# A change to a kernel

A Trainium2 kernel in raw Bass. Each change is traced through the code before it is run; then its result is given, and at the end why.

## The inputs

From the reference program:

~~~python
kernel_name = 'mk_decoder_preln_d4_seqx_r8_3357f6'
~~~

The reference program's inputs, by name, type and shape:

~~~text
x: float32 [8, 128, 128]
ctx_1024: float32 [8, 128, 128]
mask_BxSxS2_bf0: bool [8, 128, 128]
L0_attn_Wq: float32 [128, 1024]
L0_attn_Wkv: float32 [128, 64]
L0_attn_null_kv: float32 [64]
L0_attn_Wout: float32 [1024, 128]
L0_xattn_Wk: float32 [128, 128]
L0_xattn_bk: float32 [128]
L0_xattn_Wq: float32 [128, 128]
L0_xattn_bq: float32 [128]
L0_xattn_Wv: float32 [128, 128]
L0_xattn_bv: float32 [128]
L0_xattn_W1: float32 [128, 512]
L0_xattn_b1: float32 [512]
L0_xattn_W2: float32 [512, 128]
L0_xattn_b2: float32 [128]
L0_ffn_w_gate: float32 [512, 128]
L0_ffn_w_up: float32 [512, 128]
L0_ffn_w_down: float32 [128, 512]
L1_attn_in_proj_w: float32 [644, 128]
L1_attn_conv_w: float32 [384, 4]
L1_attn_conv_b: float32 [384]
L1_attn_init_states: float32 [4, 64, 64]
L1_attn_dt_bias: float32 [4]
L1_attn_A_log: float32 [4]
L1_attn_D: float32 [4]
L1_attn_norm_w: float32 [256]
L1_attn_out_proj_w: float32 [128, 256]
L1_xattn_wq_w: float32 [128, 128]
L1_xattn_wq_b: float32 [128]
L1_xattn_wk_w: float32 [128, 128]
L1_xattn_wk_b: float32 [128]
L1_xattn_wv_w: float32 [128, 128]
L1_xattn_wv_b: float32 [128]
L1_xattn_wo_w: float32 [128, 128]
L1_xattn_wo_b: float32 [128]
L1_ffn_router_scale: float32 [128]
L1_ffn_router_w: float32 [128, 8]
L1_ffn_gating_w: float32 [8, 2, 256, 128]
L1_ffn_linear_w: float32 [8, 256, 128]
L1_ffn_per_expert_scale: float32 [8]
L2_attn_Wq: float32 [128, 768]
L2_attn_Wk: float32 [128, 768]
L2_attn_Wv: float32 [128, 1536]
L2_attn_Wg: float32 [128, 1536]
L2_attn_Wo: float32 [1536, 128]
L2_attn_conv_q: float32 [768, 4]
L2_attn_conv_k: float32 [768, 4]
L2_attn_conv_v: float32 [1536, 4]
L2_attn_Wgk: float32 [128, 12]
L2_attn_Wb: float32 [128, 12]
L2_attn_b_b: float32 [12]
L2_attn_A_log: float32 [12]
L2_attn_dt_bias: float32 [12]
L2_attn_g_norm_weight: float32 [128]
L2_xattn_w_q: float32 [128, 128]
L2_xattn_b_q: float32 [128]
L2_xattn_w_k: float32 [128, 128]
L2_xattn_b_k: float32 [128]
L2_xattn_w_v: float32 [128, 128]
L2_xattn_b_v: float32 [128]
L2_xattn_w_o: float32 [128, 128]
L2_xattn_b_o: float32 [128]
L2_ffn_router_w: float32 [64, 128]
L2_ffn_correction_bias: float32 [64]
L2_ffn_up_w: float32 [64, 128, 64]
L2_ffn_down_w: float32 [64, 64, 128]
L2_ffn_shared_up_w: float32 [128, 256]
L2_ffn_shared_down_w: float32 [256, 128]
L3_attn_w_r: float32 [128, 128]
L3_attn_w_k: float32 [128, 128]
L3_attn_w_v: float32 [128, 128]
L3_attn_w_g: float32 [128, 128]
L3_attn_w_o: float32 [128, 128]
L3_attn_time_maa_k: float32 [128]
L3_attn_time_maa_v: float32 [128]
L3_attn_time_maa_r: float32 [128]
L3_attn_time_maa_g: float32 [128]
L3_attn_time_decay: float32 [16]
L3_attn_time_faaaa: float32 [16]
L3_attn_ln_g: float32 [128]
L3_attn_ln_b: float32 [128]
L3_xattn_Wq: float32 [128, 128]
L3_xattn_Wk: float32 [128, 128]
L3_xattn_Wv: float32 [128, 128]
L3_xattn_Wo: float32 [128, 128]
L3_ffn_W1: float32 [8, 128, 512]
L3_ffn_b1: float32 [8, 512]
L3_ffn_W2: float32 [8, 512, 128]
L3_ffn_b2: float32 [8, 128]
L3_ffn_Wr: float32 [128, 8]
L3_ffn_br: float32 [8]
~~~

## The kernel

This version passes the check below. Parts that the changes do not touch are left out, as marked.

~~~python
import numpy as np
import concourse.bass as bass
from concourse import mybir
F32 = mybir.dt.float32
BF16 = mybir.dt.bfloat16
U8 = mybir.dt.uint8
ALU = mybir.AluOpType
ACT = mybir.ActivationFunctionType
X = mybir.AxisListType.X
B, T, D = 8, 128, 128
H, HD = 16, 8
TOK = B * T
HALF = 512
# ... lines 14 to 21 left out
def pipeline(engine, step, per, lag, units=None):
# ... lines 23 to 31 left out
def has_unit(i, r, back, per, units=None):
    units = B // 2 * per if units is None else units
    return not isinstance(i, int) or 0 <= per * i + r - back < units
class Stage:
# ... lines 36 to 43 left out
    def sb(self, name, shape, dtype=F32):
        return self.nc.alloc_sbuf_tensor(f"{self.name}_{name}", shape, dtype)
    def sem(self, name):
        return self.nc.alloc_semaphore(f"{self.name}_{name}")
class Pack:
    def __init__(self, tile, places, loaded):
        self.tile, self.places, self.loaded = tile, places, loaded
    def __getitem__(self, name):
        at, rows, cols = self.places[name]
# ... lines 53 to 55 left out
def bc(ap, axis, n):
    a = ap.unsqueeze(axis)
    shape = list(a.shape)
    shape[axis] = n
    return a.to_broadcast(shape)
def rows_of(ap, n):
    return ap.rearrange("p (a b) -> p a b", a=n)
def layer_norm(nc, g, st, loads, awaited):
    norm = Norm(nc, g, st, name="first_")
# ... lines 65 to 91 left out
def turn_context(nc, g, loads):
    with Stage(nc, "context") as st:
        ctx = st.sb("ctx", [T, B, D])
        loaded, turned = st.sem("loaded"), st.sem("turned")
# ... lines 96 to 132 left out
class Norm:
    def __init__(self, nc, g, st, ahead=False, name="norm_"):
        self.nc, self.g = nc, g
        name = "ahead_" if ahead else name
        (self.var_ready, self.rstd_ready, self.h_ready, self.turned, self.hT_kept) = (
            st.sem(name + s) for s in ("var_ready", "rstd_ready", "h_ready", "turned", "hT_kept"))
        self.stats, self.moments, self.var, self.rstd, self.power = g.norm_scratch
        self.rooted, self.scaled, self.kept = 0, 0, 0
# ... lines 141 to 144 left out
    def take_moments(self, dve, half, eps=1e-5):
# ... lines 146 to 156 left out
    def invert(self, pool, half):
        if half < self.rooted:
            return
        b = slice(4 * half, 4 * half + 4)
        pool.wait_ge(self.var_ready, half + 1 - self.rooted)
        self.nc.gpsimd.tensor_tensor(self.rstd[:, b], self.var[:, b], self.power[:, b], ALU.pow).then_inc(self.rstd_ready, 1)
# ... lines 163 to 171 left out
    def turn(self, pe, half, bank):
        if half < self.kept:
            return
        for j in range(4):
            if half >= self.scaled:
                pe.wait_ge(self.h_ready, 4 * (half - self.scaled) + j + 1)
            last = self.nc.tensor.transpose(bank[:, j * T:(j + 1) * T], self.g.h[:, 4 * half + j, :], self.g.ident)
        last.then_inc(self.turned, 1)
# ... lines 180 to 182 left out
    def keep(self, act, half, bank):
        if half < self.kept:
            return
        self.await_turned(act, half)
        self.nc.scalar.activation(self.g.hT[:, half * HALF:(half + 1) * HALF], bank[:], ACT.Copy).then_inc(self.hT_kept, 1)
# ... lines 188 to 190 left out
def multi_query_attention(nc, g, w, st):
    NH, DH, Q = 16, 64, 4
    UNITS = B * NH // Q
    SCALE = DH ** -0.5
    W = T + 2
    norm, ahead = Norm(nc, g, st), Norm(nc, g, st, ahead=True)
    qT, kvT, kv = st.sb("qT", [128, NH // 2, TOK]), st.sb("kvT", [128, B, W]), st.sb("kv", [T, B, DH])
    causal, null_wide = st.sb("causal", [T, W], BF16), st.sb("null_wide", [128, T])
    top, shift, sums, inv = (st.sb(s, [T, 4, Q]) for s in ("top", "shift", "sums", "inv"))
    p, pT, oT = st.sb("p", [T, 4, Q, W]), st.sb("pT", [T, 3, Q * T]), st.sb("oT", [128, 4, 2 * T])
    (made, kept_act, kept_dve, null_ready, null_done, scored, shifted, exped, inverted, normed, turned, pT_kept_act,
     pT_kept_dve, mixed, oT_kept, projected, added) = (
        st.sem(s) for s in ("made", "kept_act", "kept_dve", "null_ready", "null_done", "scored", "shifted", "exped",
                            "inverted", "normed", "turned", "pT_kept_act", "pT_kept_dve", "mixed", "oT_kept",
                            "projected", "added"))
    bank = g.bank
    tps, oT_bank, out_bank = bank[6], bank[7][:, 0:2 * T], bank[7][:, 2 * T:3 * T]
# ... lines 208 to 213 left out
    def part(i):
# ... lines 215 to 222 left out
    def queries(i):
        j, half = (Q0.index(i), 0) if i in Q0 else (Q1.index(i), 1)
        return qT[:, j, half * HALF:(half + 1) * HALF]
    def keys(half):
# ... lines 227 to 230 left out
    with nc.Block() as block:
# ... lines 232 to 252 left out
        def _(pe):
# ... lines 254 to 267 left out
            def scores(s):
# ... lines 269 to 281 left out
                for a in range(2):
                    nc.tensor.matmul(bank[k + a][:, 0:2 * W], g.ident_bf[:], bc(causal[:], 1, 2), start=True, stop=False,
                                     skip_group_check=True)
                for j in range(2):
                    for a in range(2):
                        last = nc.tensor.matmul(bank[k + a][:, j * W:(j + 1) * W],
                                                qT[64 * a:64 * a + 64, 2 * q + j, n * T:(n + 1) * T],
                                                kvT[64 * a:64 * a + 64, n, :], start=False, stop=True,
                                                skip_group_check=True)
                last.then_inc(scored, 1)
            def turn(m):
                pe.wait_ge(normed, m + 1)
                if m >= 1:
                    await_pT(pe, m - 1)
                for i in range(Q):
                    last = nc.tensor.transpose(tps[:, i * T:(i + 1) * T], p[:, m % 4, i, 0:T], g.ident)
                last.then_inc(turned, 1)
            def mix(m):
# ... lines 300 to 308 left out
            def project(h):
                pe.wait_ge(oT_kept, min(2 * h + 3, UNITS))
                if h >= 1:
                    pe.wait_ge(added, h)
                for m in (2 * h, 2 * h + 1):
                    for j in range(2):
                        pair = 2 * (m % 4) + j
                        last = nc.tensor.matmul(out_bank, oT[:, m % 4, j * T:(j + 1) * T],
                                                w["wout"][:, pair * D:(pair + 1) * D],
                                                start=(m % 2 == 0 and j == 0), stop=(m % 2 == 1 and j == 1))
                last.then_inc(projected, 1)
# ... lines 320 to 357 left out
        def _(act):
# ... lines 359 to 364 left out
            def weigh(s):
                act.wait_ge(shifted, s + 1)
                if s >= 4:
                    act.wait_ge(turned, s - 3)
                k = 2 * (s % 3)
                for a in range(2):
                    for j in range(2):
                        i = 2 * a + j
                        last = nc.scalar.activation(p[:, s % 4, i, 0:T + 1], bank[k + a][:, j * W:j * W + T + 1], ACT.Exp,
                                                    bias=shift[:, s % 4, i:i + 1], scale=SCALE,
                                                    accum_out=sums[:, s % 4, i:i + 1])
                last.then_inc(exped, 1)
# ... lines 377 to 401 left out
        def _(dve):
# ... lines 403 to 408 left out
            def keep_values(i, half):
                dve.wait_ge(made, MADE.index(i) + 1)
                nc.vector.tensor_tensor(kv[:, 4 * half:4 * half + 4, :], rows_of(part(i)[:, 0:4 * DH], 4),
                                        bc(w["null_row"][:, 0:DH], 1, 4), ALU.subtract).then_inc(kept_dve, 1)
            def find_shift(s):
# ... lines 414 to 416 left out
                nc.vector.tensor_scalar(shift[:, s % 4, :], top[:, s % 4, :], -SCALE, None, ALU.mult).then_inc(shifted, 1)
            def invert(m):
                dve.wait_ge(exped, m + 1)
                nc.vector.reciprocal(inv[:, m % 4, :], sums[:, m % 4, :]).then_inc(inverted, 1)
            def keep_turned(m):
                dve.wait_ge(turned, m + 1)
                if m >= 3:
                    dve.wait_ge(mixed, m - 2)
                nc.vector.tensor_copy(pT[:, m % 3, :], tps[:]).then_inc(pT_kept_dve, 1)
            def keep_mixed(m):
                dve.wait_ge(mixed, m + 1)
                if m >= 4:
                    dve.wait_ge(projected, (m - 4) // 2 + 1)
                nc.vector.tensor_copy(oT[:, m % 4, :], oT_bank).then_inc(oT_kept, 1)
            def add(h):
                dve.wait_ge(projected, h + 1)
                nc.vector.tensor_tensor(g.x[:, h // 2, :], g.x[:, h // 2, :], out_bank, ALU.add).then_inc(added, 1)
# ... lines 434 to 443 left out
            keep_values(VAL0, 0)
# ... lines 445 to 448 left out
            invert(0)
            keep_keys(KV1, 1)
            keep_queries(Q1[1])
            keep_queries(Q1[3])
            invert(1)
            keep_queries(Q1[5])
            keep_queries(Q1[7])
            keep_values(VAL1, 1)
            for s in range(2, UNITS + 6):
                if s % 2 == 1 and 0 <= s - 7:
                    add((s - 7) // 2)
                if s % 2 == 0 and 0 <= s - 3 < UNITS:
                    keep_turned(s - 3)
                if s < UNITS:
                    find_shift(s)
                if 2 <= s - 1 < UNITS:
                    invert(s - 1)
                if 0 <= s - 4 < UNITS:
                    keep_mixed(s - 4)
                if s == 24:
                    dve.drain()
                    ahead.take_moments(dve, 0)
                if s == 29:
                    dve.wait_ge(norm.turned, 2)
# ... lines 473 to 505 stand in the diff
            start_loads(sp, st.loads, [])
        @block.gpsimd
        def _(pool):
            if mask_source is not None:
                pool.wait_ge(g.mask_loaded, 16)
                nc.gpsimd.tensor_scalar(mask_source[0][:], mask_source[1][:], NEG, None, ALU.mult).then_inc(mask_ready, 1)
# ... lines 512 to 537 stand in the diff
                nc.tensor.matmul(k_bank[half][:], w["wk"], half_of(keys_from, half), start=True, stop=True).then_inc(k_made, 1)
            def make_values(half):
                nc.tensor.matmul(v_bank[half][:], g.ident, bc(w["bv"], 1, 4), start=True, stop=False, skip_group_check=True)
                for j in range(4):
                    b = 4 * half + j
                    last = nc.tensor.matmul(v_bank[half][:, j * D:(j + 1) * D], g.ctxT[:, b * T:(b + 1) * T], w["wv"],
                                            start=False, stop=True, skip_group_check=True)
                last.then_inc(v_made, 1)
# ... lines 546 to 610 stand in the diff
            if not keys_here:
                make_keys(0)
            if norm.scaled and not norm.kept:
                norm.turn(pe, 0, hT_bank[0])
            make_values(0)
            if not norm.scaled:
                norm.turn(pe, 0, hT_bank[0])
            if not norm.kept:
                make_queries(0)
# ... lines 620 to 647 stand in the diff
                act.wait_ge(shift_ready, 1)
                act.wait_ge(k_made, 1)
                for r in range(4):
                    nc.scalar.activation(ks[:, r, 0:HALF], k_bank[0][:], ACT.Identity, bias=shift[:, r:r + 1],
                                         scale=g.in_group[:, r:r + 1]).then_inc(k_kept, 1)
            def keep_queries(half):
                act.wait_ge(q_made, half + 1)
                nc.scalar.activation(half_of(qT, half), q_bank[half][:], ACT.Identity, bias=w["bq"]).then_inc(q_kept, 1)
# ... lines 656 to 679 stand in the diff
                keep_keys()
            norm.keep(act, 0, hT_bank[0])
            if not norm.kept:
                keep_queries(0)
            if keys_here:
                keep_keys()
            keep_values(0)
            norm.keep(act, 1, hT_bank[1])
# ... lines 688 to 749 stand in the diff
        g.norm_scaled, g.norm_kept = 1, 1
    return oT, ks
def cross_attention(nc, g, w, st):
    small_head_attention(nc, g, w, st, HD ** -0.5, g.ctxT, out_weight=w["wo"])
def masked_cross_attention(nc, g, w, st):
    mask = st.sb("mask", [T, B, T], BF16)
    small_head_attention(nc, g, w, st, HD ** -0.5, g.ctxT, lambda n: mask[:, n, :], (mask, g.mask8), out_weight=w["wo"])
def attention_with_mlp(nc, g, w, st):
    NJ = 4
    bank = g.bank
    oT, hid = small_head_attention(nc, g, w, st, 1.0, g.hT, lambda n: g.shifted_bf[:, 0, :])
    up, kept, down = st.sem("up"), st.sem("kept"), st.sem("down")
    ahead = Norm(nc, g, st, ahead=True)
    ternary = TernaryWeights(nc, g, st)
    with nc.Block() as block:
        @block.gpsimd
        def _(pool):
            ahead.invert(pool, 0)
        @block.tensor
        def _(pe):
            for m in range(2 * NJ):
                j, half = m % NJ, m // NJ
# ... lines 772 to 775 left out
                nc.tensor.matmul(bank[m % 6][:], w["w1"][:, j * 128:(j + 1) * 128],
                                 oT[:, half * HALF:(half + 1) * HALF], start=True, stop=True).then_inc(up, 1)
# ... lines 778 to 789 left out
        def _(act):
            for m in range(2 * NJ):
                j, half = m % NJ, m // NJ
                act.wait_ge(up, m + 1)
                nc.scalar.activation(hid[:, j, half * HALF:(half + 1) * HALF], bank[m % 6][:], ACT.Gelu,
                                     bias=w["b1"][:, j:j + 1]).then_inc(kept, 1)
        @block.vector
        def _(dve):
            def add(half):
                b = slice(4 * half, 4 * half + 4)
                dve.wait_ge(down, half + 1)
                nc.vector.tensor_tensor(g.x[:, b, :], g.x[:, b, :], rows_of(bank[6 + half][:], 4), ALU.add)
# ... lines 802 to 825 left out
        self.nc.tensor.matmul(bank[:, 0:3], self.g.const["ones"], self.rowsum[:], start=True, stop=True).then_inc(self.means, 1)
# ... lines 827 to 839 left out
class SoftmaxRouter:
    E = 8
    def __init__(self, nc, g, w, st):
        self.nc, self.g, self.w = nc, g, w
        E = self.E
        self.combine = st.sb("combine", [T, B, E])
        self.logit, self.best, self.keep = st.sb("logit", [T, B, E]), st.sb("best", [T, B, 8]), st.sb("keep", [T, B, E])
        self.total, self.combT = st.sb("total", [T, B]), st.sb("combT", [E, TOK])
        self.made, self.centered, self.exped, self.routed, self.combine_turned, self.combT_kept, self.biases = (
            st.sem(s) for s in ("made", "centered", "exped", "routed", "combine_turned", "combT_kept", "biases"))
# ... lines 850 to 876 left out
        for half in range(2):
# ... lines 878 to 880 left out
    def vector(self, dve):
        nc, g, w, E = self.nc, self.g, self.w, self.E
        logit, best, keep, total = self.logit, self.best, self.keep, self.total
# ... lines 884 to 903 left out
        for half in range(2):
            b = slice(4 * half, 4 * half + 4)
            self.nc.vector.tensor_tensor(self.g.x[:, b, :], self.g.x[:, b, :], rows_of(self.g.bank[6 + half][:], 4), ALU.add)
class RenormedRouter:
    E = 8
    def __init__(self, nc, g, w, st):
        self.nc, self.g, self.w = nc, g, w
        E = self.E
# ... lines 912 to 914 left out
        self.logit, self.best, self.keep = st.sb("logit", [T, B, E]), st.sb("best", [T, B, 8]), st.sb("keep", [T, B, E])
        self.total, self.fix = st.sb("total", [T, B]), st.sb("fix", [T, B])
        self.power_set, self.squared, self.rms_ready, self.router_ready, self.made, self.centered, self.exped = (
            st.sem(s) for s in ("power_set", "squared", "rms_ready", "router_ready", "made", "centered", "exped"))
# ... lines 919 to 945 left out
    def vector(self, dve):
        nc, g, w, E = self.nc, self.g, self.w, self.E
        logit, best, keep, total, fix = self.logit, self.best, self.keep, self.total, self.fix
# ... lines 949 to 973 left out
class GroupedRouter:
    E, G, SCALE = 64, 8, 2.5
    def __init__(self, nc, g, w, st):
        self.nc, self.g, self.w = nc, g, w
        E, G = self.E, self.G
        self.combine = st.sb("combine", [T, B, E])
        self.score, self.biased, self.chosen, self.rest = (st.sb(s, [T, B, E]) for s in ("score", "biased", "chosen", "rest"))
# ... lines 981 to 986 left out
    def groups(self, t, half):
# ... lines 988 to 1001 left out
    def score_groups(self, dve, half):
        nc, G = self.nc, self.G
        score, biased, chosen, rest = (self.of(t, half) for t in (self.score, self.biased, self.chosen, self.rest))
# ... lines 1005 to 1020 left out
        nc, G = self.nc, self.G
# ... lines 1022 to 1037 left out
    def choose_experts(self, dve, half):
        nc = self.nc
        biased, rest, best = (self.of(t, half) for t in (self.biased, self.rest, self.best))
# ... lines 1041 to 1046 left out
    def weigh_experts(self, dve, half):
        nc = self.nc
        score, chosen, rest, combine = (self.of(t, half) for t in (self.score, self.chosen, self.rest, self.combine))
# ... lines 1050 to 1063 left out
def many_experts(nc, g, w, st):
    SHARED, TILES, AHEAD, BATCH, RING = 2, 32, 20, 4, 3
    PER_HALF = SHARED + TILES
    UNITS = 2 * PER_HALF
    norm, route = Norm(nc, g, st), GroupedRouter(nc, g, w, st)
    bank = g.bank
# ... lines 1070 to 1075 left out
        st.sem(s) for s in ("hidden", "relued", "squared", "weighed", "summed", "y_kept", "y_turned", "share_turned",
                            "share_kept", "share_written"))
# ... lines 1078 to 1080 left out
        half, j = k // PER_HALF, k % PER_HALF
        return half, j < SHARED, (TILES + j if j < SHARED else j - SHARED)
    def weighed_before(k):
        half, j = k // PER_HALF, k % PER_HALF
        return TILES * half + max(j - SHARED, 0)
    with nc.Block() as block:
# ... lines 1087 to 1196 left out
        def _(dve):
            def weigh(k):
                m = weighed_before(k)
                batch, j = m // BATCH, m % BATCH
                dve.wait_ge(squared, k + 1)
                if j == 0:
                    dve.wait_ge(share_loaded[batch % RING], 32 * (batch // RING + 1))
                nc.vector.tensor_tensor(a[:, k % AHEAD, :], a[:, k % AHEAD, :], share[:, batch % RING, j, :],
                                        ALU.mult).then_inc(weighed, 1)
# ... lines 1206 to 1232 left out
def gated_experts(nc, g, w, st):
    E, TILES = 8, 2
    norm, route = Norm(nc, g, st), RenormedRouter(nc, g, w, st)
    bank = g.bank
    act_out, aT = st.sb("act_out", [128, 2, TILES, HALF]), st.sb("aT", [128, 2, TILES, HALF])
    hidden, activated, gated, summed, added = (st.sem(s) for s in ("hidden", "activated", "gated", "summed", "added"))
# ... lines 1239 to 1309 left out
            def weigh(m):
                half, ex, u = unit(m)
                dve.wait_ge(summed, m + 1)
                dve.drain()
                for b in range(4):
                    seq = 4 * half + b
                    last = nc.vector.scalar_tensor_tensor(g.x[:, seq, :], out[u][:, b * D:(b + 1) * D],
                                                          route.combine[:, seq, ex:ex + 1], g.x[:, seq, :],
                                                          ALU.mult, ALU.add)
                last.then_inc(added, 1)
# ... lines 1320 to 1330 left out
def wide_experts(nc, g, w, st):
    E, TILES = 8, 4
    norm, route = Norm(nc, g, st), SoftmaxRouter(nc, g, w, st)
    bank = g.bank
    rows, shift = st.sb("rows", [E * TILES, 128]), st.sb("shift", [128, E * TILES])
    aT = st.sb("aT", [128, 2, TILES, HALF])
    rows_loaded, rows_turned, shift_kept, hidden, activated, summed, added = (
        st.sem(s) for s in ("rows_loaded", "rows_turned", "shift_kept", "hidden", "activated", "summed", "added"))
# ... lines 1339 to 1411 left out
            def weigh(m):
                half, ex, u = unit(m)
                dve.wait_ge(summed, m + 1)
                dve.drain()
                for b in range(4):
                    seq = 4 * half + b
                    last = nc.vector.scalar_tensor_tensor(g.x[:, seq, :], out[u][:, b * D:(b + 1) * D],
                                                          route.combine[:, seq, ex:ex + 1], g.x[:, seq, :],
                                                          ALU.mult, ALU.add)
                last.then_inc(added, 1)
# ... lines 1422 to 1431 left out
def ternary_ffn(nc, g, w, st):
    INNER, PAIRS = HALF, B // 2
    bank, wq, unit = g.bank, g.ternary_wq, g.ternary_unit
    norm, ahead = Norm(nc, g, st), Norm(nc, g, st, ahead=True)
    peak, inv = st.sb("peak", [T, B]), st.sb("inv", [T, B])
# ... lines 1437 to 1442 left out
    quantised, h_turned, hqT_kept, hidden, silu_ready, prod_ready, inverted, scaled, rounded, prod_turned, prodT_kept, made, added = (
        st.sem(s) for s in ("quantised", "h_turned", "hqT_kept", "hidden", "silu_ready", "prod_ready", "inverted", "scaled",
                            "rounded", "prod_turned", "prodT_kept", "made", "added"))
    gate, up, tps, out = bank[0:2], bank[2:4], g.bank_bf[4:6], bank[6:8]
# ... lines 1447 to 1483 left out
            def project(q):
                for u in range(2):
                    pe.wait_ge(prodT_kept, 2 * q + u + 1)
                    if q >= 1:
                        pe.wait_ge(added, 2 * q + u - 1)
                    for j in range(4):
                        last = nc.tensor.matmul(out[u][:, 0:D], prodT[:, u, j, :], wq[:, 2, j * D:(j + 1) * D],
                                                start=(j == 0), stop=(j == 3))
                    last.then_inc(made, 1)
# ... lines 1493 to 1575 left out
            def add(q):
                for n in (2 * q, 2 * q + 1):
                    dve.wait_ge(made, n + 1)
                    nc.vector.scalar_tensor_tensor(g.x[:, n, :], out[n % 2][:, 0:D], out_scale[:, n:n + 1], g.x[:, n, :],
                                                   ALU.mult, ALU.add).then_inc(added, 1)
# ... lines 1581 to 1602 left out
def time_mix(nc, g, w, st):
    bank = g.bank
    QUARTERS, PAIR, GROUP = B // 2, 2 * T, 4
    norm, ahead = Norm(nc, g, st), Norm(nc, g, st, ahead=True)
    hTp = st.sb("hTp", [D, B, T + 1])
    one_minus = st.sb("one_minus", [D, 4])
    own, earlier = st.sb("own", [D, 4, D]), st.sb("earlier", [D, 4, D])
    kT, gateT = st.sb("kT", [D, TOK]), st.sb("gateT", [D, TOK])
    rs, values = st.sb("rs", [D, GROUP, TOK]), st.sb("values", [T, B, H, 4 * HD])
    slots = values[:].rearrange("p b (j s) (t d) -> p b j (s t) d", s=4, d=HD)[:, :, :, 0::5, :]
# ... lines 1613 to 1618 left out
    root, step = st.sb("root", [T, 2 * H]), st.sb("step", [T, 2 * H])
# ... lines 1620 to 1625 left out
     var_ready, rstd_ready, rstd_turned, rstdT_kept, spread, scaled, gated, made, added) = (st.sem(x) for x in names)
    R, K, V, G = range(4)
    turn_bank, r_bank, k_bank, v_bank, g_bank = bank[0:2], (bank[2], bank[7]), (bank[3], bank[6]), (bank[4], bank[7]), bank[6:8]
    score, y_bank, c_bank, small_bank, last_bank = bank[0:4], bank[4], bank[5], bank[6], (bank[7], *bank[0:3])
# ... lines 1630 to 1688 left out
            def scores(n, tiles):
                if n % 4 == 0:
                    pe.wait_ge(r_kept, n // 4 + 1)
                    pe.wait_ge(k_kept, n // 4 + 1)
                for j in tiles:
                    if n >= 1:
                        pe.wait_ge(decayed, GROUP * (n - 1) + j + 1)
                    nc.tensor.matmul(score[j][:], kT[32 * j:32 * j + 32, n * T:(n + 1) * T],
                                     rs[32 * j:32 * j + 32, :, n * T:(n + 1) * T], start=True, stop=True).then_inc(scored, 1)
# ... lines 1698 to 1709 left out
            def center(q):
                if q >= 1:
                    pe.wait_ge(c_kept, q)
                pe.wait_ge(y_kept, q + 1)
                nc.tensor.matmul(c_bank[:, 0:PAIR], centering[:], yT[:, q % 2, :], start=True, stop=True).then_inc(c_made, 1)
# ... lines 1715 to 1736 left out
            def project(q):
                pe.wait_ge(gated, q + 1)
                for i in range(2):
                    last = nc.tensor.matmul(last_bank[q][:, PAIR + i * D:PAIR + (i + 1) * D], z[:, q % 2, i * T:(i + 1) * T], w["w_o"],
                                            start=True, stop=True)
                last.then_inc(made, 1)
# ... lines 1743 to 1811 left out
            def keep_values(half):
                act.wait_ge(cleared, half + 1)
                act.wait_ge(v_made, half + 1)
                nc.scalar.activation(slots[:, 4 * half:4 * half + 4].rearrange("p b j s d -> p (b j) s d"),
                                     v_bank[half][:].rearrange("p (m s d) -> p m s d", s=4, d=HD), ACT.Copy).then_inc(v_kept, 1)
# ... lines 1817 to 1919 left out
            def add(q):
                dve.wait_ge(made, q + 1)
                b = slice(2 * q, 2 * q + 2)
                nc.vector.tensor_tensor(g.x[:, b, :], g.x[:, b, :], rows_of(last_bank[q][:, PAIR:2 * PAIR], 2),
                                        ALU.add).then_inc(added, 1)
# ... lines 1925 to 1971 left out
def state_space(nc, g, w, st):
    norm = Norm(nc, g, st)
    NH, DH, DS, TAPS = 4, 64, 64, 4
    DI = NH * DH
    bank = g.bank
    raw = st.sb("raw", [128, 4, B, T + TAPS - 1])
# ... lines 1978 to 1981 left out
    rows = (128, 128, DS, DS)
    proj, raw_kept, convolved, z_made, z_kept, dt_made, pads_set, abs_ready, e_ready, u_ready, log_ready, rate_ready = (
        st.sem(x) for x in ("proj", "raw_kept", "convolved", "z_made", "z_kept", "dt_made", "pads_set", "abs_ready",
                            "e_ready", "u_ready", "log_ready", "rate_ready"))
# ... lines 1986 to 2084 left out
    staged, exponents, prods, decay_ready, pairs, summed, y_made, rms_ready, y_ready, y_turned, yT_kept, made, added = (
        st.sem(x) for x in ("staged", "exponents", "prods", "decay_ready", "pairs", "summed", "y_made", "rms_ready", "y_ready",
                            "y_turned", "yT_kept", "made", "added"))
    heads = lambda t: t.rearrange("p (h d) -> p h d", h=NH)
    mixed, seg, xps, yps, out = bank[0:2], bank[2:4], bank[4:6], bank[6], bank[7]
# ... lines 2090 to 2211 left out
def delta_rule(nc, g, w, st):
    norm, ahead = Norm(nc, g, st), Norm(nc, g, st, ahead=True)
    NH, DK, DV, TAPS, G, NB = 12, 64, 128, 4, 4, 32
# ... lines 2215 to 2217 left out
    bank, banks = g.bank, g.banks
    TILES = [M for M in range(8 * GROUPS) if M < 8 or M % 8 < 4]
# ... lines 2220 to 3254 left out
~~~

## The check

Each version is built for the chip and then run in the instruction-level simulator with its race detector on. The run must end, and the outputs must be finite and agree with the reference within bounds. A version can fail by a data race, a semaphore race, a deadlock, NaN or inf, wrong values, a read of memory that it has not written, or a refusal by the build. The simulator fills memory that was never written with NaN and refuses most reads of bytes that still belong to an earlier tile.

## Change 1, to the kernel above

~~~diff
--- before.py
+++ after.py
@@ -473,33 +473,35 @@
                     ahead.scale(dve, 0)
     g.norm_scaled, g.norm_kept = 1, 1
 def small_head_attention(nc, g, w, st, scale, keys_from, mask=None, mask_source=None, out_weight=None):
-    PAIRS = 2 * B
+    LAST = B + 3
+    G = 4
     carries = out_weight is not None
     norm = Norm(nc, g, st)
     ahead = Norm(nc, g, st, ahead=True) if carries else None
     ks, values = st.sb("ks", [128, 4, TOK]), st.sb("values", [T, B, H, 4 * HD])
-    shift, kT = st.sb("shift", [128, 4]), st.sb("kT", [128, HALF])
-    slots = values[:].rearrange("p b (j s) (t d) -> p b j (s t) d", s=4, d=HD)[:, :, :, 0::5, :]
+    shift, kT, minus = st.sb("shift", [128, 4]), st.sb("kT", [128, HALF]), st.sb("minus", [128, 4, T])
+    slots = values[:].rearrange("p b (j s) (t d) -> p (b j) (s t) d", s=2, d=HD)[:, :, 0::5, :]
+    counters = values[:].rearrange("p b (j s) d -> p (b j) (s d)", s=2)[:, :, 2 * HD::4 * HD + 1]
     qT, oT = st.sb("qT", [128, TOK]), st.sb("oT", [128, TOK])
-    top = st.sb("top", [T, 4, 4])
-    p, pT = st.sb("p", [T, 4, HALF]), st.sb("pT", [T, 2, 4, HALF])
-    raw, inv, inv_wide = st.sb("raw", [128, 2, 2, T]), st.sb("inv", [T, 2, H]), st.sb("inv_wide", [T, 2, H, HD])
-    (cleared, shift_ready, mask_ready, q_made, q_kept, k_made, k_kept, k_kept_too, kT_kept, v_made, v_kept, biased, scored,
-     centered, exped, turned, pT_kept, mixed, raw_kept, sums_turned, inverted, widened, spread, normed, projected, added) = (
-        st.sem(s) for s in ("cleared", "shift_ready", "mask_ready", "q_made", "q_kept", "k_made", "k_kept", "k_kept_too",
-                            "kT_kept", "v_made", "v_kept", "biased", "scored", "centered", "exped", "turned", "pT_kept",
-                            "mixed", "raw_kept", "sums_turned", "inverted", "widened", "spread", "normed", "projected",
-                            "added"))
+    top, topT = st.sb("top", [T, 128]), st.sb("topT", [128, T])
+    pT, raw = st.sb("pT", [T, 2, H, T]), st.sb("raw", [128, 2, T])
+    inv, o = st.sb("inv", [T, H // 2, 2]), st.sb("o", [T, H // 2, 2, HD])
+    (cleared, shift_ready, minus_ready, mask_ready, q_made, q_kept, k_made, k_kept, k_kept_too,
+     kT_kept, v_made, v_kept, biased, scored, topped, top_turned, topT_kept, flipped, exped, mixed, raw_kept, turned,
+     normed, o_turned, oT_kept, projected, added) = (
+        st.sem(s) for s in ("cleared", "shift_ready", "minus_ready", "mask_ready", "q_made",
+                            "q_kept", "k_made", "k_kept", "k_kept_too", "kT_kept", "v_made", "v_kept", "biased", "scored",
+                            "topped", "top_turned", "topT_kept", "flipped", "exped", "mixed", "raw_kept", "turned",
+                            "normed", "o_turned", "oT_kept", "projected", "added"))
     bank = g.bank
-    score, tps, mix = bank[0:4], bank[4:6], bank[6:8]
+    score, flip = bank[0:4], bank[4:8]
+    mix, o_bank, top_bank = bank[0], bank[1][:, 0:T], bank[3][:, 0:T]
+    turned_bank, out_bank = bank[4], bank[5][:, 0:D]
     hT_bank, q_bank, k_bank, v_bank = (bank[0], bank[4]), (bank[2], bank[5]), (bank[1], bank[6]), (bank[3], bank[7])
     keys_here = keys_from is g.hT
     last_bias = "bo" in w.places and out_weight is not None
     def half_of(t, half):
         return t[:, half * HALF:(half + 1) * HALF]
-    def mix_part(n, part):
-        return mix[n % 2][:, part * T:(part + 1) * T]
-    VALUES, SUMS, TURNED, SPREAD, PROJECTED = 0, 1, 2, 3, 0
     with nc.Block() as block:
         @block.sync
         def _(sp):
@@ -512,26 +514,25 @@
             pool.wait_ge(w.loaded, 16)
             nc.gpsimd.tensor_tensor(shift[:], g.in_group[:], w["bk"].to_broadcast([128, 4]), ALU.mult).then_inc(shift_ready, 1)
             for b in range(4):
-                last = nc.gpsimd.memset(values[:, b, :, :], 0.0)
-            last.then_inc(cleared, 1)
+                nc.gpsimd.memset(values[:, b, :, :], 0.0)
+            nc.gpsimd.memset(top[:], 0.0)
+            nc.gpsimd.tensor_scalar(minus[:], bc(g.in_group[:], 2, T), -1.0, None, ALU.mult).then_inc(minus_ready, 1)
+            pool.drain()
+            nc.gpsimd.memset(counters[:, 0:32, :], 1.0).then_inc(cleared, 1)
             norm.invert(pool, 0)
             norm.invert(pool, 1)
-            pool.wait_ge(norm.h_ready, 4 * (2 - norm.scaled))
             for b in range(4, B):
-                last = nc.gpsimd.memset(values[:, b, :, :], 0.0)
-            last.then_inc(cleared, 1)
+                nc.gpsimd.memset(values[:, b, :, :], 0.0)
+            pool.drain()
+            nc.gpsimd.memset(counters[:, 32:64, :], 1.0).then_inc(cleared, 1)
             pool.wait_ge(kT_kept, 1)
             nc.gpsimd.tensor_tensor(ks[:, :, HALF:TOK], bc(kT[:], 1, 4), bc(g.in_group[:], 2, HALF),
                                     ALU.mult).then_inc(k_kept_too, 1)
             if last_bias:
+                pool.wait_ge(norm.h_ready, 4 * (2 - norm.scaled))
                 nc.gpsimd.tensor_tensor(g.x[:], g.x[:], bc(w["bo"], 1, B), ALU.add).then_inc(biased, 1)
-            for n in range(B):
-                pool.wait_ge(inverted, n + 1)
-                if n >= 2:
-                    pool.wait_ge(spread, n - 1)
-                nc.gpsimd.tensor_copy(inv_wide[:, n % 2], bc(inv[:, n % 2, :], 2, HD)).then_inc(widened, 1)
-                if carries and n == 5:
-                    ahead.invert(pool, 0)
+            if carries:
+                ahead.invert(pool, 0)
         @block.tensor
         def _(pe):
             def make_keys(half):
@@ -546,65 +547,88 @@
             def make_queries(half):
                 norm.await_kept(pe, half)
                 nc.tensor.matmul(q_bank[half][:], w["wq"], half_of(g.hT, half), start=True, stop=True).then_inc(q_made, 1)
-            def scores(P):
-                n, pair = P // 2, P % 2
-                if P == 0:
+            def scores(n):
+                if n == 0:
                     pe.wait_ge(q_kept, 1)
                     pe.wait_ge(k_kept, 4)
-                if P == 1:
                     pe.wait_ge(v_kept, 1)
-                if n >= 1:
-                    pe.wait_ge(centered, 2 * (P - 2) + 2)
-                if P == 8:
+                if n == 4:
                     pe.wait_ge(q_kept, 2)
                     pe.wait_ge(k_kept_too, 1)
-                groups = (2 * pair, 2 * pair + 1)
+                if n >= 1:
+                    pe.wait_ge(topT_kept, n)
+                if n >= 3:
+                    pe.wait_ge(raw_kept, n - 2)
+                if n >= 4:
+                    pe.wait_ge(oT_kept, n - 3)
                 if mask is not None:
-                    if P == 0 and mask_source is not None:
+                    if n == 0 and mask_source is not None:
                         pe.wait_ge(mask_ready, 1)
-                    for i in groups:
+                    for i in range(G):
                         nc.tensor.matmul(score[i][:], g.ident_bf[:], bc(mask(n), 1, 4), start=True, stop=False)
-                for i in groups:
-                    last = nc.tensor.matmul(score[i][:], qT[32 * i:32 * i + 32, n * T:(n + 1) * T],
-                                            ks[32 * i:32 * i + 32, :, n * T:(n + 1) * T], start=mask is None, stop=True)
-                    last.then_inc(scored, 1)
-            def turn(P):
-                if P == 0:
-                    pe.wait_ge(q_kept, 2)
-                for e in range(2):
-                    m = 2 * P + e
-                    pe.wait_ge(exped, m + 1)
-                    if m >= 2:
-                        pe.wait_ge(pT_kept, m - 1)
-                    for s in range(4):
-                        last = nc.tensor.transpose(tps[e][:, s * T:(s + 1) * T], p[:, m % 4, s * T:(s + 1) * T], g.ident)
-                    last.then_inc(turned, 1)
+                for i in range(G):
+                    rows = slice(32 * i, 32 * i + 32)
+                    nc.tensor.matmul(score[i][:], qT[rows, n * T:(n + 1) * T], ks[rows, :, n * T:(n + 1) * T],
+                                     start=mask is None, stop=True).then_inc(scored, 1)
+            def flip_scores(n):
+                pe.wait_ge(topT_kept, n + 1)
+                if n == 0:
+                    pe.wait_ge(v_kept, 2)
+                    pe.wait_ge(minus_ready, 1)
+                if n >= 1:
+                    pe.wait_ge(exped, G * n)
+                if n >= 2:
+                    pe.wait_ge(normed, n - 1)
+                if n >= 3 and out_weight is not None:
+                    pe.wait_ge(added, n - 2)
+                if mask is not None:
+                    for i in range(G):
+                        nc.tensor.matmul(flip[i][:], mask(n), bc(g.ident_bf[:], 1, 4), start=True, stop=False,
+                                         skip_group_check=True)
+                for r in range(4):
+                    for i in range(G):
+                        rows = slice(32 * i, 32 * i + 32)
+                        nc.tensor.matmul(flip[i][:, r * T:(r + 1) * T], ks[rows, r, n * T:(n + 1) * T],
+                                         qT[rows, n * T:(n + 1) * T], start=(mask is None and r == 0), stop=False,
+                                         skip_group_check=True)
+                for r in range(4):
+                    for i in range(G):
+                        rows = slice(32 * i, 32 * i + 32)
+                        last = nc.tensor.matmul(flip[i][:, r * T:(r + 1) * T], minus[rows, r, :], topT[rows, :],
+                                                start=False, stop=True, skip_group_check=True)
+                        if r == 3:
+                            last.then_inc(flipped, 1)
             def mix_values(n):
-                pe.wait_ge(pT_kept, 4 * n + 4)
-                if n == 0:
-                    pe.wait_ge(kT_kept, 1)
-                if n == 1:
-                    pe.wait_ge(v_kept, 2)
-                if n >= 2:
-                    pe.wait_ge(added if out_weight is not None else normed, n - 1)
-                for part, ones in ((VALUES, False), (SUMS, True)):
-                    for s in range(4):
+                pe.wait_ge(exped, G * (n + 1))
+                if n + 2 < B:
+                    pe.wait_ge(topped, G * (n + 2) + 1)
+                for R in range(2):
+                    for s in range(2):
                         for j in range(4):
-                            lhsT = g.ones_slots[:, s, :] if ones else values[:, n, 4 * j + s, :]
-                            last = nc.tensor.matmul(mix[n % 2][32 * j:32 * j + 32, part * T:(part + 1) * T], lhsT,
-                                                    pT[:, n % 2, j, s * T:(s + 1) * T], start=(s == 0), stop=(s == 3))
+                            h = 8 * R + 2 * j + s
+                            last = nc.tensor.matmul(mix[32 * j:32 * j + 32, R * T:(R + 1) * T], values[:, n, h, :],
+                                                    pT[:, n % 2, h, :], start=(s == 0), stop=(s == 1))
                 last.then_inc(mixed, 1)
-            def turn_sums(n):
+            def turn_out(n):
+                pe.wait_ge(normed, n + 1)
+                if n + 3 < B:
+                    pe.wait_ge(topped, G * (n + 3) + 2)
+                nc.tensor.transpose(o_bank, o[:].rearrange("p m s d -> p (m s d)"), g.ident).then_inc(o_turned, 1)
+            def turn_top(n):
+                pe.wait_ge(topped, G * (n + 1))
+                nc.tensor.transpose(top_bank, top[:], g.ident).then_inc(top_turned, 1)
+            def project(n):
+                pe.wait_ge(oT_kept, n + 1)
+                if n + 2 < B:
+                    pe.wait_ge(exped, G * (n + 2) + 2)
+                nc.tensor.matmul(out_bank, oT[:, n * T:(n + 1) * T], out_weight, start=True, stop=True).then_inc(projected, 1)
+            def turn_mixed(n):
                 pe.wait_ge(raw_kept, n + 1)
-                nc.tensor.transpose(mix_part(n, TURNED), raw[:, n % 2, 1, :], g.ident).then_inc(sums_turned, 1)
-            def spread_inverse(n):
-                pe.wait_ge(widened, n + 1)
-                nc.tensor.matmul(mix_part(n, SPREAD), inv_wide[:, n % 2].rearrange("p h d -> p (h d)"), g.ident,
-                                 start=True, stop=True).then_inc(spread, 1)
-            def project(n):
-                pe.wait_ge(normed, n + 1)
-                nc.tensor.matmul(mix_part(n, PROJECTED), oT[:, n * T:(n + 1) * T], out_weight,
-                                 start=True, stop=True).then_inc(projected, 1)
+                if n + 1 < B:
+                    pe.wait_ge(exped, G * (n + 1) + 1)
+                for R in range(2):
+                    last = nc.tensor.transpose(turned_bank[:, R * T:(R + 1) * T], raw[:, R, :], g.ident)
+                last.then_inc(turned, 1)
             pe.wait_ge(w.loaded, 16)
             if norm.kept:
                 make_queries(0)
@@ -620,28 +644,28 @@
             if keys_here:
                 make_keys(0)
             scores(0)
-            scores(1)
             norm.turn(pe, 1, hT_bank[1])
             make_queries(1)
             make_keys(1)
             make_values(1)
-            for P in range(PAIRS + 4):
-                n = P // 2
-                if P % 2 == 0 and 2 <= n <= B + 1:
-                    spread_inverse(n - 2)
-                if P % 2 == 0 and 1 <= n <= B:
-                    mix_values(n - 1)
-                if P % 2 == 1 and n - 2 >= 0 and out_weight is not None:
-                    project(n - 2)
-                if P % 2 == 1 and 1 <= n <= B:
-                    turn_sums(n - 1)
-                if P < PAIRS:
-                    turn(P)
-                if P + 2 < PAIRS:
-                    scores(P + 2)
-                if carries and P == PAIRS:
-                    pe.wait_ge(centered, 2 * (PAIRS - 2) + 2)
-                    ahead.turn(pe, 0, score[0])
+            turn_top(0)
+            for k in range(1, LAST):
+                if k < B:
+                    scores(k)
+                if 0 <= k - 1 < B:
+                    flip_scores(k - 1)
+                if 0 <= k - 2 < B:
+                    mix_values(k - 2)
+                if 0 <= k - 3 < B:
+                    turn_out(k - 3)
+                if k < B:
+                    turn_top(k)
+                if 0 <= k - 3 < B and out_weight is not None:
+                    project(k - 3)
+                if 0 <= k - 2 < B:
+                    turn_mixed(k - 2)
+                if carries and k == B:
+                    ahead.turn(pe, 0, score[2])
         @block.scalar
         def _(act):
             def keep_keys():
@@ -656,24 +680,21 @@
             def keep_values(half):
                 act.wait_ge(cleared, half + 1)
                 act.wait_ge(v_made, half + 1)
-                nc.scalar.activation(slots[:, 4 * half:4 * half + 4].rearrange("p b j s d -> p (b j) s d"),
-                                     v_bank[half][:].rearrange("p (m s d) -> p m s d", s=4, d=HD), ACT.Copy).then_inc(v_kept, 1)
-            def weigh(P):
-                for m in (2 * P, 2 * P + 1):
-                    act.wait_ge(centered, m + 1)
-                    nc.scalar.activation(p[:, m % 4, :], p[:, m % 4, :], ACT.Exp, scale=scale).then_inc(exped, 1)
-            def keep(P):
-                n = P // 2
-                if P % 2 == 0 and n >= 2:
+                nc.scalar.activation(slots[:, 32 * half:32 * half + 32], v_bank[half][:].rearrange("p (m s d) -> p m s d", s=2, d=HD),
+                                     ACT.Copy).then_inc(v_kept, 1)
+            def weigh(n, banks):
+                if n >= 2:
                     act.wait_ge(mixed, n - 1)
-                for e in range(2):
-                    act.wait_ge(turned, 2 * P + e + 1)
-                    nc.scalar.activation(pT[:, n % 2, 2 * (P % 2) + e, :], tps[e][:], ACT.Copy).then_inc(pT_kept, 1)
+                for i in banks:
+                    act.wait_ge(flipped, G * n + i + 1)
+                    nc.scalar.activation(pT[:, n % 2, 4 * i:4 * i + 4, :], rows_of(flip[i][:], 4), ACT.Exp,
+                                         scale=scale).then_inc(exped, 1)
+            def keep_out(n):
+                act.wait_ge(o_turned, n + 1)
+                nc.scalar.activation(oT[:, n * T:(n + 1) * T], o_bank, ACT.Copy).then_inc(oT_kept, 1)
             def keep_raw(n):
                 act.wait_ge(mixed, n + 1)
-                if n >= 2:
-                    act.wait_ge(normed, n - 1)
-                nc.scalar.activation(raw[:, n % 2, :, :], rows_of(mix[n % 2][:, 0:2 * T], 2), ACT.Copy).then_inc(raw_kept, 1)
+                nc.scalar.activation(raw[:], rows_of(mix[:, 0:2 * T], 2), ACT.Copy).then_inc(raw_kept, 1)
             if norm.kept:
                 keep_queries(0)
             if not keys_here:
@@ -688,62 +709,59 @@
             keep_queries(1)
             act.wait_ge(k_made, 2)
             nc.scalar.activation(kT[:], k_bank[1][:], ACT.Identity, bias=w["bk"]).then_inc(kT_kept, 1)
-            for P in range(PAIRS + 1):
-                if P < PAIRS:
-                    weigh(P)
-                if P == 1:
-                    keep_values(1)
-                if P % 2 == 0 and P >= 2:
-                    keep_raw(P // 2 - 1)
-                if P < PAIRS:
-                    keep(P)
-                if carries and P == PAIRS:
-                    ahead.keep(act, 0, score[0])
+            keep_values(1)
+            for k in range(1, LAST):
+                if 0 <= k - 1 < B:
+                    weigh(k - 1, (0, 1))
+                if 0 <= k - 3 < B:
+                    keep_out(k - 3)
+                if 0 <= k - 2 < B:
+                    keep_raw(k - 2)
+                if 0 <= k - 1 < B:
+                    weigh(k - 1, (2, 3))
+                if carries and k == B:
+                    ahead.keep(act, 0, score[2])
         @block.vector
         def _(dve):
-            def center(P):
-                groups = (2 * (P % 2), 2 * (P % 2) + 1)
-                for e, i in enumerate(groups):
-                    dve.wait_ge(scored, 2 * P + e + 1)
-                    nc.vector.tensor_reduce(top[:, i, :], rows_of(score[i][:], 4), X, ALU.max)
+            def find_top(n):
+                if n >= 1:
+                    dve.wait_ge(top_turned, n)
+                for i in range(G):
+                    dve.wait_ge(scored, G * n + i + 1)
+                    nc.vector.tensor_reduce(top[:, 32 * i:32 * i + 32:HD], rows_of(score[i][:], 4), X,
+                                            ALU.max).then_inc(topped, 1)
+            def keep_top(n):
+                dve.wait_ge(top_turned, n + 1)
+                nc.vector.tensor_copy(topT[:], top_bank).then_inc(topT_kept, 1)
+            def normalise(n):
+                dve.wait_ge(turned, n + 1)
+                heads = rows_of(turned_bank[:, 0:2 * T], H // 2)
+                nc.vector.reciprocal(inv[:], heads[:, :, 2 * HD:2 * HD + 2])
                 dve.drain()
-                for e, i in enumerate(groups):
-                    if P >= 2:
-                        dve.wait_ge(turned, 2 * (P - 2) + e + 1)
-                    nc.vector.tensor_tensor(rows_of(p[:, i, :], 4), rows_of(score[i][:], 4), bc(top[:, i, :], 2, T),
-                                            ALU.subtract).then_inc(centered, 1)
-            def invert(n):
-                dve.wait_ge(sums_turned, n + 1)
-                if n >= 2:
-                    dve.wait_ge(widened, n - 1)
-                nc.vector.reciprocal(inv[:, n % 2, :], rows_of(mix_part(n, TURNED), H)[:, :, 0]).then_inc(inverted, 1)
-            def normalise(n):
-                dve.wait_ge(spread, n + 1)
-                nc.vector.tensor_tensor(oT[:, n * T:(n + 1) * T], raw[:, n % 2, 0, :], mix_part(n, SPREAD),
-                                        ALU.mult).then_inc(normed, 1)
+                nc.vector.tensor_tensor(o[:], heads[:, :, 0:2 * HD].rearrange("p m (s d) -> p m s d", s=2),
+                                        bc(inv[:], 3, HD), ALU.mult).then_inc(normed, 1)
             def add(n):
                 if n == 0 and last_bias:
                     dve.wait_ge(biased, 1)
                 dve.wait_ge(projected, n + 1)
-                nc.vector.tensor_tensor(g.x[:, n, :], g.x[:, n, :], mix_part(n, PROJECTED), ALU.add).then_inc(added, 1)
+                nc.vector.tensor_tensor(g.x[:, n, :], g.x[:, n, :], out_bank, ALU.add).then_inc(added, 1)
             norm.take_moments(dve, 0)
             norm.take_moments(dve, 1)
             norm.scale(dve, 0)
             norm.scale(dve, 1)
-            for P in range(PAIRS + 4):
-                n = P // 2
-                if P < PAIRS:
-                    center(P)
-                if P % 2 == 1 and n - 2 >= 0 and out_weight is not None:
-                    add(n - 2)
-                if P % 2 == 1 and 1 <= n <= B:
-                    invert(n - 1)
-                if P % 2 == 0 and 2 <= n <= B + 1:
-                    normalise(n - 2)
-                if carries and P == 11:
+            dve.wait_ge(minus_ready, 1)
+            for k in range(LAST):
+                if k < B:
+                    find_top(k)
+                    keep_top(k)
+                if 0 <= k - 3 < B and out_weight is not None:
+                    add(k - 3)
+                if 0 <= k - 2 < B:
+                    normalise(k - 2)
+                if carries and k == 7:
                     dve.drain()
                     ahead.take_moments(dve, 0)
-                if carries and P == 14:
+                if carries and k == 8:
                     norm.await_turned(dve, 1)
                     ahead.scale(dve, 0)
     if carries:
~~~

### Trace

1. Hunks in order.
 - Setup: `PAIRS` goes; `LAST = 11` and `G = 4` come. `values` gets two-head `slots` and `counters`. New `minus`, `topT`, `o`; `top`, `pT`, `raw`, `inv` reshaped; `p` and `inv_wide` go. 27 semaphores replace 26. Banks: score 0-3, flip 4-7, mix 0, `o_bank` 1, `top_bank` 3, `turned_bank` 4, `out_bank` 5.
 - Pool: zeroes `top`, makes `minus`, writes ones into `counters`, loses the widening loop, moves the `h_ready` wait.
 - PE: per-sequence `scores`, new `flip_scores`, `mix_values`, `turn_out`, `turn_top`, `project`, `turn_mixed`, and a new loop.
 - ACT: `weigh` takes Exp straight from PSUM into `pT`; `keep_out`, `keep_raw`.
 - DVE: `find_top`, `keep_top`, `normalise`, `add`; ahead at k=7 and k=8.

2. Views. `(s t)` has 8 entries and `0::5` takes 0 and 5: head s=0 in columns 0:8, s=1 in 8:16. `(s d)` has 64 columns and `16::33` takes 16 and 49, thus column 16 of head s=0 and column 17 of head s=1. There are 8 head pairs per sequence, so `0:32` is four sequences. The V bank splits as 32·2·8 = 512. All agree.

3. Space: `p` was 8 KiB per partition; `minus` adds 2 KiB, `top`, `topT` and `o` 0.5 KiB each, `pT` stays 16 KiB, `raw` shrinks and `inv_wide` goes. SBUF use falls. The name list and the target tuple both count 27.

4. Pool. Do the ones race the zeros? `pool.drain()` stands between. Is `top` zeroed before `find_top(0)`? The memset precedes `minus` on the Pool, each core takes its instructions in order, and completion needs all eight cores; DVE does `dve.wait_ge(minus_ready, 1)`. `keep_values` waits `cleared` half+1, raised after the ones. The bias add still waits `h_ready` before writing `g.x`, so the reads by `scale` are over. Removing that wait from the second memset exposes only `values`, whose half 1 ACT touches after `cleared` 2.

5. Max arithmetic. `top[:, 32*i:32*i+32:HD]` has 4 columns, 32i+8r, matching the reduce output [T,4]. The other columns stay zero. After `turn_top`, row 32i+8r of `topT` holds head 4i+r. `minus[rows, r, :]` is -1 on the rows of group r only (the per-group mask that keys already use), so the product is -max of that head, over [key, query]. `ks` stationary with `qT` moving gives the same orientation. The mask as stationary operand against a repeated identity gives mask[query,key] at [key,query]. The signs and layout fit.

6. Accumulation bits. Unmasked: only r=0 has start. It clears the whole bank; r=1..3 then overwrite where bits are clear, and the `minus` products add. The Trainium skill's PSUM page states this rule. Masked: the 512-column start matmul sets every bit and the rest add. Row tile i writes only bank 4+i, so different row tiles never share a bank. `flipped` is raised at r=3, after all four blocks of that bank.

7. Mix. h = 8R+2j+s reads `pT[:, n%2, h]`, written as 4i+r. Output quadrant j holds two heads in rows 0:16, sums in 16 and 17, zeros above. Does R=1's start harm R=0? It clears R=0's bits, but that group is complete, and data stays. All 128 partitions × 256 columns are written before `raw` reads them. After transposing, m = 4R+j and head = 2m+s, so `(m s d)` is feature order. The reciprocal sees sums near 1 or more, since the maximum was subtracted. The normalise reads one PSUM operand and one SBUF operand, three free dims, with a drain after the reciprocal.

8. Prologue banks. `scores(0)` waits `q_kept` 1, `k_kept` 4, `v_kept` 1, clearing banks 0-3. `flip_scores(0)` waits `v_kept` 2, which follows hT, Q and K half 1 on ACT's FIFO, clearing banks 4-7.

9. Middle trip k=5, bank by bank.
 - Bank 0: `mix_values(3)` waits `topped` 21, find_top(5) i=0. `scores(6)` waits `raw_kept` 4, which covers keep_raw(3).
 - Bank 1: `turn_out(2)` waits `topped` 22; `scores(6)` waits `oT_kept` 3.
 - Bank 3: `turn_top(5)` waits `topped` 24; `scores(6)` waits `topT_kept` 6.
 - Bank 4: `turn_mixed(3)` waits `exped` 17, weigh(4) bank 0 of flip; `flip_scores(5)` waits `normed` 4.
 - Bank 5: `project(2)` waits `exped` 18; `flip_scores(5)` waits `added` 3.
 - Banks 6, 7: `flip_scores(5)` waits `exped` 20.

10. Tail, where later scores and flips no longer provide waits. `mix_values(6)` at k=8 over bank 0: PE already waited `raw_kept` 6 in `turn_mixed(5)`. `mix_values(7)`: `raw_kept` 7 in `turn_mixed(6)`. `turn_out(5)` follows `exped` 28, raised after keep_out(4) on ACT; `turn_out(6)` follows `exped` 32, after keep_out(5); `turn_out(7)` follows `raw_kept` 8, after keep_out(6). `project(6)` has no `added` wait: its `oT_kept` 7 descends from normalise(6), which follows add(5) on DVE at k=8. `project(7)` descends from normalise(7), after add(6). `turn_mixed(7)` over bank 4: `turn_out(6)` waited `normed` 7. No gap remains, with or without `out_weight`.

11. SBUF reuse. `top`: find_top(n) waits `top_turned` n. `topT`: keep_top(n) waits turn_top(n), after flip_scores(n-1) on PE. `raw`: keep_raw(n) waits mix(n), issued after turn_mixed(n-1); matmuls complete in program order. `o`: normalise(n) waits turn_mixed(n), after turn_out(n-1). `pT`: weigh(n) waits `mixed` n-1. `inv`: normalise(n) waits turn_mixed(n), after turn_out(n-1), which waited `normed` n, raised by the earlier reader of `inv`.

12. Deadlock at k: scores(k) needs keep_top(k-1), keep_raw(k-3), keep_out(k-4), all of trip k-1. Flip(k-1) needs exps and normed of trip k-1. Mix needs find_top(k), ahead of keep_top(k) on DVE. project(k-3) needs keep_out(k-3), behind weigh banks 0,1 of flip(k-1), already issued. turn_mixed needs keep_raw(k-2), likewise. add and normalise follow. At k=0, turn_top(0) waits `topped` 4, raised by find_top(0) after `scored` 4, and DVE's `minus_ready` comes before any Pool wait on norm. No cycle.

13. Ahead. At k=7 add(4) is done, so x[0:4] is final, and a drain precedes the moments. At k=8 `ahead.scale` follows add(5) and normalise(6), whose PE sources precede `ahead.turn`. `score[2]` is bank 2, last read by find_top(7), covered by `topT_kept` 8. Pool reaches `ahead.invert` after finite earlier work. The bodies of `take_moments` and `scale` are left out, but their calls keep their order.

14. Weighing: values, bits, banks and counts all close. The riskiest new access is `project(6)` overwriting bank 5 without an `added` wait; it closes through `pe.wait_ge(oT_kept, n + 1)` and DVE's order of `add(k - 3)` before `normalise(k - 2)`. The forecast is a pass, with some doubt left for builder rules on the new views.

Verdict before the run: it passes the check (chance of passing: 86 in 100).

### Result

The version passed the check. It also gave the right result on a Trainium2 chip.

## Why change 1 passed

A near version failed with a data race:

~~~text
PsumBankConflict: PSUM bank conflict (core 0): PE WRITE(banks) and the earlier PE WRITE(banks) both use PSUM bank 1, partitions 0-31, and nothing orders them: the earlier instruction is PE instruction #512 and engine PE is only synchronized with PE instructions through #510. PSUM collision: two Tensor Engine matmuls from different row tiles (stationary operands at SBUF partitions 32 and 0, tiling mode 32x128) write the same PSUM bank quadrant (partitions 0-127 and 0-127) without ordering. The PE array runs different row tiles of one tiling mode concurrently; on trn2 this is NRT error 1004 (PSUM_COLLISION) at 4 or more fp32 columns per matmul and silently wrong sums at 1-2 columns.
[cut]
~~~

From that version to this one (the hunks that bear on the fault; 10 others are left out):

~~~diff
--- before.py
+++ after.py
@@ -575,15 +563,12 @@
                     pe.wait_ge(oT_kept, n - 3)
                 if mask is not None:
-                    for step in range(G):
-                        for c in range(G):
-                            i = (c + step) % G
-                            keys = slice(32 * c, 32 * c + 32)
-                            nc.tensor.matmul(rows_of(score[i][:], 4)[:, :, keys], maskT[keys, n % masks, :],
-                                             bc(g.ident_bf[keys, keys], 1, 4), start=(step == 0), stop=False,
-                                             skip_group_check=True)
+                    if n == 0 and mask_source is not None:
+                        pe.wait_ge(mask_ready, 1)
+                    for i in range(G):
+                        nc.tensor.matmul(score[i][:], g.ident_bf[:], bc(mask(n), 1, 4), start=True, stop=False)
                 for i in range(G):
                     rows = slice(32 * i, 32 * i + 32)
                     nc.tensor.matmul(score[i][:], qT[rows, n * T:(n + 1) * T], ks[rows, :, n * T:(n + 1) * T],
-                                     start=mask is None, stop=True, skip_group_check=True).then_inc(scored, 1)
+                                     start=mask is None, stop=True).then_inc(scored, 1)
             def flip_scores(n):
                 pe.wait_ge(topT_kept, n + 1)
@@ -598,11 +583,7 @@
                     pe.wait_ge(added, n - 2)
                 if mask is not None:
-                    for step in range(G):
-                        for c in range(G):
-                            i = (c + step) % G
-                            queries = slice(32 * c, 32 * c + 32)
-                            nc.tensor.matmul(rows_of(flip[i][:], 4)[:, :, queries], mask(n)[queries, :],
-                                             bc(g.ident_bf[queries, queries], 1, 4), start=(step == 0), stop=False,
-                                             skip_group_check=True)
+                    for i in range(G):
+                        nc.tensor.matmul(flip[i][:], mask(n), bc(g.ident_bf[:], 1, 4), start=True, stop=False,
+                                         skip_group_check=True)
                 for r in range(4):
                     for i in range(G):
~~~

The easiest place to break was PE writes into one PSUM bank from different row tiles. In `scores` and `flip_scores`, `rows = slice(32 * i, 32 * i + 32)` is paired with `score[i]` or `flip[i]`, so each 32-row matmul into a bank uses the same row tile. The `minus[rows, r, :]` products keep that pairing. The mask goes in as one full 128-row matmul per bank, from `g.ident_bf[:]` or `mask(n)`.

The near version cut the mask into 32-row pieces with `i = (c + step) % G`. At step 0, c=1 writes `score[1]` from partition 32. At step 1, c=0 writes `score[1]` from partition 0. These are likely the reported pair: PSUM bank 1, stationary operands at SBUF partitions 32 and 0. PE program order did not protect them.

The deciding rule comes from the message, and the PSUM page of the Trainium skill agrees: different row tiles of one tiling mode may not write one bank quadrant unordered. `flip_scores` had the same rotation over banks 4 to 7; no run shows it failing there. The reuse of banks 0, 1, 3, 4 and 5 by later steps is ordered by the `topped`, `exped`, `raw_kept`, `oT_kept`, `topT_kept`, `normed` and `added` waits.

The trace in hindsight. The forecast was right. Step 6 decided it: "Row tile i writes only bank 4+i, so different row tiles never share a bank". It says this for the flip banks only; the same pairing holds in `scores` for banks 0 to 3, which the trace did not spell out. Steps 9 and 10 close bank reuse, and their counts (21, 22, 24, 17, 18, 20, then 28 and 32) recount correctly. Step 14 ranked `project(6)` as riskiest, while the near version broke on row tiles. Step 5 rested on `g.in_group`, whose definition is left out, and step 13 on the bodies of `take_moments` and `scale`. The pass, with the right result on the chip, settles the doubt about builder rules on the new views.

To carry over. When a change cuts matmuls into 32-row pieces, list the stationary operand's start partition for each write to each PSUM bank, and check that unordered writes from different row tiles of one tiling mode never meet in one bank quadrant.
